# Start-up reordering (weight loads on a second queue, first-batch statistics earlier) and a finer hand-over from the FFN hidden split to the down projection

A Trainium2 kernel in raw Bass, reviewed for correctness before it was run.

## The reference

~~~python
import numpy as np
import jax
import jax.numpy as jnp
def _softmax(x, axis=-1):
    return jax.nn.softmax(x, axis=axis)
def _gelu(x):
    return jax.nn.gelu(x, approximate=True)
def _silu(x):
    return jax.nn.silu(x)
def _sigmoid(x):
    return jax.nn.sigmoid(x)
def _layernorm(x, axis=-1, eps=1e-05):
    m = jnp.mean(x, axis=axis, keepdims=True)
    v = jnp.var(x, axis=axis, keepdims=True)
    return (x - m) / jnp.sqrt(v + eps)
def _scatter_add(tgt, idx, src, axis=0):
    return tgt.at[idx].add(src)
def _segment_sum(src, seg, n):
    return jax.ops.segment_sum(src, seg, n)
kernel_name = 'mk_sandwich_d1_jaxref_r4_3d54b5'
def setup_inputs(seed: int=0):
    np.random.seed(seed)
    _w = jnp.asarray
    def _L0_attn_setup():
        import jax, jax.numpy as jnp
        import numpy as np
        D_M = 256
        D_K = 256
        D_V = 256
        key = jax.random.key(seed)
        k1, k2, k3 = jax.random.split(key, 3)
        t = jax.random.normal(k1, (4, 512, D_M), dtype=jnp.float32)
        W_qkv = jax.random.normal(k2, (2 * D_K + D_V, D_M), dtype=jnp.float32) * (1.0 / np.sqrt(D_M))
        b_qkv = jax.random.normal(k3, (2 * D_K + D_V,), dtype=jnp.float32) * 0.01
        return {'t': t, 'W_qkv': W_qkv, 'b_qkv': b_qkv}
    _L0_attn_in = _L0_attn_setup()
    def _L0_ffn_setup():
        import jax, jax.numpy as jnp
        import numpy as np
        DIM = 256
        HIDDEN = 768
        SCALE = 1.0 / 127.0
        def _dequant(w_int, dtype):
            return w_int.astype(dtype) * jnp.asarray(SCALE, dtype)
        key = jax.random.key(seed)
        k_x, k_g, k_u, k_d = jax.random.split(key, 4)
        x = jax.random.normal(k_x, (4, 512, DIM), dtype=jnp.float32)
        w_gate = jax.random.randint(k_g, (HIDDEN, DIM), -127, 128, dtype=jnp.int32)
        w_up = jax.random.randint(k_u, (HIDDEN, DIM), -127, 128, dtype=jnp.int32)
        w_down = jax.random.randint(k_d, (DIM, HIDDEN), -127, 128, dtype=jnp.int32)
        return {'x': x, 'w_gate': w_gate, 'w_up': w_up, 'w_down': w_down}
    _L0_ffn_in = _L0_ffn_setup()
    _d = {'L0_attn_t': _L0_attn_in['t'], 'L0_attn_W_qkv': _L0_attn_in['W_qkv'], 'L0_attn_b_qkv': _L0_attn_in['b_qkv'], 'L0_ffn_w_gate': _L0_ffn_in['w_gate'], 'L0_ffn_w_up': _L0_ffn_in['w_up'], 'L0_ffn_w_down': _L0_ffn_in['w_down']}
    _x0 = _d['L0_attn_t']
    _d['L0_attn_t'] = jax.random.normal(jax.random.fold_in(jax.random.key(seed), 1), (16, 1024, 256), dtype=_x0.dtype)
    del _x0
    return _d
def reference(L0_attn_t, L0_attn_W_qkv, L0_attn_b_qkv, L0_ffn_w_gate, L0_ffn_w_up, L0_ffn_w_down):
    def _L0_attn_ref(t, W_qkv, b_qkv):
        import jax, jax.numpy as jnp
        import numpy as np
        D_M = 256
        D_K = 256
        D_V = 256
        qkv = jnp.einsum('bnd,ed->bne', t, W_qkv) + b_qkv
        Q = qkv[:, :, :D_K]
        K = qkv[:, :, D_K:2 * D_K]
        V = qkv[:, :, 2 * D_K:]
        scores = jnp.einsum('bqd,bkd->bqk', Q, K) / jnp.sqrt(jnp.float32(D_K)).astype(Q.dtype)
        attn = jax.nn.softmax(scores, axis=-1)
        return jnp.einsum('bqk,bkv->bqv', attn, V)
    def _L0_ffn_ref(x, w_gate, w_up, w_down):
        import jax, jax.numpy as jnp
        import numpy as np
        DIM = 256
        HIDDEN = 768
        SCALE = 1.0 / 127.0
        def _dequant(w_int, dtype):
            return w_int.astype(dtype) * jnp.asarray(SCALE, dtype)
        wg = _dequant(w_gate, x.dtype)
        wu = _dequant(w_up, x.dtype)
        wd = _dequant(w_down, x.dtype)
        gate = jnp.einsum('bsd,hd->bsh', x, wg)
        up = jnp.einsum('bsd,hd->bsh', x, wu)
        h = jax.nn.silu(gate) * up
        return jnp.einsum('bsh,dh->bsd', h, wd)
    x = L0_attn_t
    x = x + _layernorm(_L0_attn_ref(_layernorm(x, axis=-1), L0_attn_W_qkv, L0_attn_b_qkv), axis=-1)
    x = x + _layernorm(_L0_ffn_ref(_layernorm(x, axis=-1), L0_ffn_w_gate, L0_ffn_w_up, L0_ffn_w_down), axis=-1)
    return x
_drawn_inputs = setup_inputs
def setup_inputs(seed=0):
    import zlib
    import numpy as np
    out = dict(_drawn_inputs(seed))
    spreads = {}
    factors = {}
    for name, (base, spread) in spreads.items():
        noise = np.random.default_rng([zlib.crc32(name.encode()), seed]).standard_normal(out[name].shape)
        drawn = base * np.exp(spread * noise) if base else spread * noise
        out[name] = jnp.asarray(drawn.astype(out[name].dtype))
    for name, factor in factors.items():
        out[name] = (out[name] * factor).astype(out[name].dtype)
    return out
~~~

## The kernel before

This version passed the check below.

~~~python
import concourse.bass as bass
from concourse import mybir
from contextlib import ExitStack
B, N, D, F = 16, 1024, 256, 768
NT = N // 128
NC = F // 128
EPS = 1e-5
SCALE = 1.0 / 127.0
class Queues:
    def __init__(self):
        self.ops = {e: [] for e in ("pe", "act", "dve", "pool", "sp")}
        self.count = {}
    def put(self, engine, fn, waits=(), sig=None, step=1):
        got = None
        if sig is not None:
            self.count[sig] = self.count.get(sig, 0) + step
            got = (sig, self.count[sig])
        self.ops[engine].append((fn, [w for w in waits if w is not None], sig, step))
        return got
    def play(self, engine, handle, sems, part, seen, *args):
        for fn, waits, sig, step in part:
            for name, value in waits:
                if seen.get(name, 0) < value:
                    handle.wait_ge(sems[name], value)
                    seen[name] = value
            inst = fn(handle, *args)
            if sig is not None:
                inst.then_inc(sems[sig], step)
def sandwich(nc, x_d, wqkv_d, b_d, wg_d, wu_d, wd_d, out_d):
    f32 = mybir.dt.float32
    f32r = mybir.dt.float32r
    i32 = mybir.dt.int32
    ALU = mybir.AluOpType
    ACT = mybir.ActivationFunctionType
    AX = mybir.AxisListType
    ctx = ExitStack()
    with ctx:
        def sb(name, shape, dt=f32):
            return ctx.enter_context(nc.sbuf_tensor(name, shape, dt))
        def pb(name, shape):
            return ctx.enter_context(nc.psum_tensor(name, shape, f32))
        X = [sb(f"X{i}", [128, NT, D]) for i in range(2)]
        xh, xl = sb("xh", [128, NT, D], f32r), sb("xl", [128, NT, D], f32r)
        xTh, xTl = sb("xTh", [128, 2, N], f32r), sb("xTl", [128, 2, N], f32r)
        zTh, zTl = sb("zTh", [128, 2, N], f32r), sb("zTl", [128, 2, N], f32r)
        P = sb("P", [128, 3, N])
        PTh, PTl = sb("PTh", [128, NT, 512], f32r), sb("PTl", [128, NT, 512], f32r)
        oTh, oTl = sb("oTh", [128, 2, 512], f32r), sb("oTl", [128, 2, 512], f32r)
        yTh, yTl = sb("yTh", [128, 2, 512], f32r), sb("yTl", [128, 2, 512], f32r)
        xn = sb("xn", [128, NT, D])
        yt = sb("yt", [128, 4, D])
        yn = sb("yn", [128, 4, D])
        hf = sb("hf", [128, 3, 512])
        gs = sb("gs", [128, NC, D])
        ft = sb("ft", [128, 4, D])
        Ah, Al = sb("Ah", [128, 2, D], f32r), sb("Al", [128, 2, D], f32r)
        Vh, Vl = sb("Vh", [128, 2, D], f32r), sb("Vl", [128, 2, D], f32r)
        Gh, Gl = sb("Gh", [128, 2, F], f32r), sb("Gl", [128, 2, F], f32r)
        Uh, Ul = sb("Uh", [128, 2, F], f32r), sb("Ul", [128, 2, F], f32r)
        Wh, Wl = sb("Wh", [128, NC, D], f32r), sb("Wl", [128, NC, D], f32r)
        cb = sb("cb", [128, 2])
        bq = sb("bq", [128, 2])
        b1 = sb("b1", [1, 3 * D])
        bvb = sb("bvb", [128, D])
        one1 = sb("one1", [1, 128])
        ones = sb("ones", [128, 1])
        mhalf = sb("mhalf", [128, NT])
        ident = sb("ident", [128, 128])
        fl = sb("fl", [128, 8])
        flag = sb("flag", [1, 1], i32)
        st1, mv1, rs1 = sb("st1", [128, NT, 6]), sb("mv1", [128, NT, 2]), sb("rs1", [128, NT])
        st2, mv2, rs2 = sb("st2", [128, 4, 6]), sb("mv2", [128, 4, 2]), sb("rs2", [128, 4])
        st3, mv3, rs3 = sb("st3", [128, 4, 6]), sb("mv3", [128, 4, 2]), sb("rs3", [128, 4])
        st4, mv4, rs4 = sb("st4", [128, 4, 6]), sb("mv4", [128, 4, 2]), sb("rs4", [128, 4])
        nmx = sb("nmx", [128, 4])
        rsum = sb("rsum", [128, 8])
        rinv = sb("rinv", [128, 8])
        SB = [pb("S0", [128, 1024]), pb("S1", [128, 1024])]
        TB = [pb("T0", [128, 512]), pb("T1", [128, 512])]
        OB = [pb("O0", [128, 512]), pb("O1", [128, 512])]
        q = Queues()
        put = q.put
        sfree = [(), ()]
        tfree = [(), ()]
        ofree = [(), ()]
        tturn = [0]
        def tbank():
            i = tturn[0] % 2
            tturn[0] += 1
            return i
        def f(ap):
            return ap.bitcast(f32)
        def split(src, hi, lo, ready, after=(), bias=None):
            if bias is None:
                h = put("act", lambda e: e.activation(hi, src, ACT.Copy), [ready, *after], "a_hi")
                l = put("dve", lambda e: e.tensor_tensor(out=lo, in0=src, in1=f(hi), op=ALU.subtract),
                        [ready, h, *after], "v_lo")
            else:
                h = put("act", lambda e: e.activation(hi, src, ACT.Identity, bias=bias), [ready, *after], "a_hi")
                l = put("dve", lambda e: e.scalar_tensor_tensor(out=lo, in0=src, scalar=bias, in1=f(hi),
                                                               op0=ALU.add, op1=ALU.subtract),
                        [ready, h, *after], "v_lo")
            return h, l
        def mm3(pe, out, pairs, start=True, stop=True):
            terms = []
            for sh, sl, mh, ml in pairs:
                terms += [(sh, mh), (sh, ml), (sl, mh)]
            for i, (s, m) in enumerate(terms):
                last = pe.matmul(out, s, m, start=(start and i == 0), stop=(stop and i == len(terms) - 1))
            return last
        wq_s = X[1][:, 0:6, :]
        stage = [gs[:, 0:4, :], gs[:, 4:6, :], ft[:, :, :], hf[:, 0, :].rearrange("p (c d) -> p c d", d=D)]
        d_t = [yt[:, 0:3, :].rearrange("p a b -> p (a b)"), yn[:, 0:3, :].rearrange("p a b -> p (a b)")]
        l_w = put("sp", lambda e: e.dma_start(wq_s, wqkv_d.rearrange("(c p) d -> p c d", p=128)), (), "d_wqkv", 16)
        l_b = put("sp", lambda e: e.dma_start(b1[:, :], b_d.rearrange("(a n) -> a n", a=1)), (), "d_bias", 16)
        loads = {}
        def load_x(b, after=()):
            loads[b] = put("sp", lambda e: e.dma_start(X[b % 2][:, :, :], x_d[b, :, :].rearrange("(p t) d -> p t d", t=NT)),
                           after, f"d_x{b % 2}", 16)
        load_x(0)
        for w, (dram, name) in enumerate(((wg_d, "d_g"), (wu_d, "d_u"))):
            for n, (c0, c1) in enumerate(((0, 4), (4, 6))):
                l = put("sp", lambda e, w=w, n=n, c0=c0, c1=c1, dram=dram: e.dma_start(
                    stage[2 * w + n].bitcast(i32), dram[c0 * 128:c1 * 128, :].rearrange("(c p) d -> p c d", p=128)), (), name, 16)
            if w == 0:
                l_g = l
        l_u = l
        for i in range(2):
            l_d = put("sp", lambda e, i=i: e.dma_start(d_t[i].bitcast(i32), wd_d[i * 128:(i + 1) * 128, :]), (), "d_d", 16)
        c_id = put("pool", lambda e: e.memset(ident[:, :], 0.0), (), "p_const")
        c_id = put("pool", lambda e: e.affine_select(out=ident[:, :], in_=ident[:, :], compare_op=ALU.not_equal,
                                                     fill=1.0, base=0, pattern=[[-1, 128]], channel_multiplier=1),
                   [c_id], "p_const")
        c_on = put("pool", lambda e: e.memset(ones[:, :], 1.0), (), "p_const")
        c_on = put("pool", lambda e: e.memset(one1[:, :], 1.0), (), "p_const")
        c_on = put("pool", lambda e: e.memset(mhalf[:, :], -0.5), (), "p_const")
        for di in range(2):
            k = tbank()
            m = put("pe", lambda e, di=di, k=k, **_: [
                e.matmul(TB[k][:, 0:D], wq_s[:, c, di * 128:(di + 1) * 128], wq_s[:, 2 + c, :],
                         start=(c == 0), stop=(c == 1)) for c in range(2)][-1],
                    [l_w, *tfree[k]], "t_w")
            h = put("act", lambda e, di=di, k=k: e.activation(Ah[:, di, :], TB[k][:, 0:D], ACT.Copy, scale=1.0 / 16), [m], "a_hi")
            l = put("dve", lambda e, di=di, k=k: e.scalar_tensor_tensor(
                out=Al[:, di, :], in0=TB[k][:, 0:D], scalar=1.0 / 16, in1=f(Ah[:, di, :]),
                op0=ALU.mult, op1=ALU.subtract), [m, h], "v_lo")
            tfree[k] = (h, l)
        A_ok = (h, l)
        k = tbank()
        for c in range(2):
            m = put("pe", lambda e, c=c, k=k, **_: e.matmul(TB[k][:, c:c + 1], b1[0:1, c * 128:(c + 1) * 128], one1[0:1, 0:1],
                                                            start=True, stop=True), [l_b, c_on, *tfree[k]], "t_w")
        v0 = put("dve", lambda e, k=k: e.tensor_copy(bq[:, :], TB[k][:, 0:2]), [m], "v_w")
        tfree[k] = (v0,)
        k = tbank()
        for dj in range(2):
            m = put("pe", lambda e, dj=dj, k=k, **_: [
                e.matmul(TB[k][:, dj:dj + 1], wq_s[:, 2 + c, dj * 128:(dj + 1) * 128], bq[:, c:c + 1],
                         start=(c == 0), stop=(c == 1)) for c in range(2)][-1],
                    [l_w, v0, *tfree[k]], "t_w")
        m = put("pe", lambda e, k=k, **_: e.matmul(TB[k][:, 256:512], one1[0:1, :], b1[0:1, 2 * D:3 * D], start=True, stop=True),
                [c_on], "t_w")
        v1 = put("dve", lambda e, k=k: e.tensor_scalar(cb[:, :], TB[k][:, 0:2], scalar1=1.0 / 16, scalar2=None, op0=ALU.mult),
                 [m], "v_w")
        v2 = put("dve", lambda e, k=k: e.tensor_copy(bvb[:, :], TB[k][:, 256:512]), [m], "v_w")
        tfree[k] = (v2,)
        bias_ok = v2
        def transposed(blocks, out_h, out_l, ready, after=(), bank=None):
            if bank is None:
                k = tbank()
                ps, free = TB[k], tfree[k]
            else:
                k, ps, free = None, *bank
            n = len(blocks)
            m = put("pe", lambda e, **_: [
                e.transpose(ps[:, j * 128:(j + 1) * 128], blk, ident[:, :]) for j, blk in enumerate(blocks)][-1],
                    [*ready, *free], "t_tr")
            src = ps[:, 0:n * 128]
            if len(out_h.shape) == 3:
                src = src.rearrange("p (a b) -> p a b", a=out_h.shape[1])
            h, l = split(src, out_h, out_l, m, after)
            if bank is None:
                tfree[k] = (h, l)
            return m, (h, l)
        for di in range(2):
            _, V_ok = transposed([wq_s[:, 4 + c, di * 128:(di + 1) * 128] for c in range(2)],
                                 Vh[:, di, :], Vl[:, di, :], [l_w, c_id])
        w_end = V_ok
        def norm_stats(srcs, st, mv, ts, waits, after):
            got = [put("dve", lambda e, s=s, t=t: e.bn_stats(st[:, t, :], s), w, "v_st") for s, t, w in zip(srcs, ts, waits)]
            for t, a, w in zip(ts, got, after):
                m = put("dve", lambda e, t=t: e.bn_aggr(mv[:, t, :], st[:, t, :]), [a, w], "v_mv")
            return m
        def inv_std(rs, mv, eps, waits, sig):
            a = put("pool", lambda e: e.tensor_scalar(rs, mv, scalar1=eps, scalar2=None, op0=ALU.add), waits, sig)
            return put("pool", lambda e: e.tensor_tensor(out=rs, in0=rs, in1=mhalf[:, 0:rs.shape[1]], op=ALU.pow),
                       [a, c_on], sig)
        last = {}
        def stats1(b):
            X_ = X[b % 2]
            m = norm_stats([X_[:, t, :] for t in range(NT)], st1, mv1, range(NT), [[loads[b]]] * NT,
                           [last.get(f"xn{t}") for t in range(NT)])
            last["rs1"] = inv_std(rs1[:, :], mv1[:, :, 1], EPS, [m], "p_rs1")
        def xnorm(b):
            X_ = X[b % 2]
            for t in range(NT):
                last[f"xn{t}"] = put("dve", lambda e, t=t: e.tensor_scalar(
                    xn[:, t, :], X_[:, t, :], scalar1=mv1[:, t, 0:1], scalar2=rs1[:, t:t + 1],
                    op0=ALU.subtract, op1=ALU.mult), [last["rs1"], last.get(f"xl{t}"), last.get("xT_pe")], "v_xn")
            last["xnorm_of"] = {**last.get("xnorm_of", {}), b: last[f"xn{NT - 1}"]}
        def xsplit(b, ts):
            for t in ts:
                h = put("act", lambda e, t=t: e.activation(xh[:, t, :], xn[:, t, :], ACT.Copy),
                        [last[f"xn{t}"], last.get("PV")], "a_xh")
                last[f"xl{t}"] = put("pool", lambda e, t=t: e.tensor_tensor(
                    out=xl[:, t, :], in0=xn[:, t, :], in1=f(xh[:, t, :]), op=ALU.subtract), [h, last.get("PV")], "p_xl")
            last["xhat"] = last[f"xl{ts[-1]}"]
        def xtrans(b, t, bank=None):
            last["xT_pe"], last[f"xT{t // 4}"] = transposed(
                [xn[:, t + j, d * 128:(d + 1) * 128] for d in range(2) for j in range(2)],
                xTh[:, :, t * 128:(t + 2) * 128], xTl[:, :, t * 128:(t + 2) * 128],
                [last[f"xn{t + 1}"], c_id], [last.get("S")], bank)
        def zproj(b, g):
            for dj in range(2):
                k = tbank()
                m = put("pe", lambda e, k=k, dj=dj, **_: mm3(e, TB[k][:, :], [
                    (Ah[:, di, dj * 128:(dj + 1) * 128], Al[:, di, dj * 128:(dj + 1) * 128],
                     xTh[:, di, g * 512:(g + 1) * 512], xTl[:, di, g * 512:(g + 1) * 512]) for di in range(2)]),
                        [*A_ok, *last[f"xT{g}"], *tfree[k]], "t_z")
                h, l = split(TB[k][:, :], zTh[:, dj, g * 512:(g + 1) * 512], zTl[:, dj, g * 512:(g + 1) * 512],
                             m, [bias_ok, last.get("S")], bias=cb[:, dj:dj + 1])
                tfree[k] = (h, l)
            last[f"z{g}"] = (h, l)
        def scores(b, g, t):
            i = (4 * g + t)
            k, col = i % 2, i * 128
            m = None
            for half in range(2):
                m = put("pe", lambda e, half=half, **_: mm3(e, SB[k][:, half * 512:(half + 1) * 512], [
                    (zTh[:, dj, col:col + 128], zTl[:, dj, col:col + 128],
                     xTh[:, dj, half * 512:(half + 1) * 512], xTl[:, dj, half * 512:(half + 1) * 512]) for dj in range(2)]),
                        [*last[f"z{g}"], *last[f"xT{half}"], *sfree[k]], "t_S")
            last["S"] = m
            c = i % 4
            x = put("dve", lambda e: e.tensor_reduce(nmx[:, c:c + 1], SB[k][:, :], axis=AX.X, op=ALU.max, negate=True),
                    [m, last.get(f"exp{c}")], "v_max")
            last[f"max{i}"] = x
            last[f"Sm{i}"] = m
        def expo(b, g, t):
            i = 4 * g + t
            k, c, pbuf = i % 2, i % 4, i % 3
            e_ = put("act", lambda e: e.activation(P[:, pbuf, :], SB[k][:, :], ACT.Exp, bias=nmx[:, c:c + 1],
                                                  accum_out=rsum[:, i:i + 1]),
                     [last[f"max{i}"], last.get(f"PT{pbuf}"), last.get("wprep"), last.get(f"rinv{g}")], "a_exp")
            sfree[k] = (e_,)
            last[f"exp{c}"] = e_
            last[f"e{i}"] = e_
        def ptrans(b, g, t):
            i = 4 * g + t
            pbuf = i % 3
            for half in range(2):
                m, ok = transposed([P[:, pbuf, (4 * half + j) * 128:(4 * half + j + 1) * 128] for j in range(4)],
                                   PTh[:, 4 * half:4 * half + 4, t * 128:(t + 1) * 128],
                                   PTl[:, 4 * half:4 * half + 4, t * 128:(t + 1) * 128],
                                   [last[f"e{i}"]], [last.get("PV"), last.get("DN")])
                last[f"PTok{half}"] = ok
            last[f"PT{pbuf}"] = m
        def pv(b, g, between=None):
            last[f"rinv{g}"] = put("dve", lambda e: e.reciprocal(rinv[:, 4 * g:4 * g + 4], rsum[:, 4 * g:4 * g + 4]),
                                   [last[f"e{4 * g + 3}"], last.get(f"Y{g}")], "v_rinv")
            for dh in range(2):
                for q0 in range(0, NT, 4):
                    if between:
                        between(2 * dh + q0 // 4)
                    m = put("pe", lambda e, dh=dh, q0=q0, **_: mm3(e, OB[dh][:, :], [
                        (xh[:, kt, dh * 128:(dh + 1) * 128], xl[:, kt, dh * 128:(dh + 1) * 128],
                         PTh[:, kt, :], PTl[:, kt, :]) for kt in range(q0, q0 + 4)], q0 == 0, q0 == 4),
                            [*last[f"PTok{q0 // 4}"], last["xhat"], *ofree[dh]], "t_PV")
                last[f"PVm{dh}"] = m
            last["PV"] = m
        def pv_out(b, g, dhs=(0, 1)):
            for dh in dhs:
                h, l = split(OB[dh][:, :], oTh[:, dh, :], oTl[:, dh, :], last[f"PVm{dh}"], [last.get("Yp")])
                ofree[dh] = (h, l)
                last["oT"] = (h, l)
        def ymm(b, g, ts, banks, between=None):
            todo = []
            for t0 in ts[::2]:
                pair = []
                for t in (t0, t0 + 1):
                    if t == 3 and between:
                        between()
                    out, free, setfree = banks(t)
                    m = put("pe", lambda e, t=t, out=out, **_: mm3(e, out, [
                        (oTh[:, dh, t * 128:(t + 1) * 128], oTl[:, dh, t * 128:(t + 1) * 128],
                         Vh[:, dh, :], Vl[:, dh, :]) for dh in range(2)]),
                            [*last["oT"], *V_ok, *free], "t_Y")
                    pair.append((t, out))
                last["Yp"] = m
                todo.append((m, pair, setfree))
            last["Ytodo"] = todo
        def after_y(b, g):
            X_ = X[b % 2]
            for m, pair, setfree in last["Ytodo"]:
                ys = []
                for t, out in pair:
                    i = 4 * g + t
                    ys.append(put("dve", lambda e, t=t, i=i, out=out: e.scalar_tensor_tensor(
                        out=yt[:, t, :], in0=out, scalar=rinv[:, i:i + 1], in1=bvb[:, :], op0=ALU.mult, op1=ALU.add),
                            [m, last[f"rinv{g}"], last.get(f"yadd{t}"), last.get("wprep"), bias_ok], "v_y"))
                last[f"Y{g}"] = ys[-1]
                setfree(ys[-1])
                ts = [t for t, _ in pair]
                mv = norm_stats([yt[:, t, :] for t in ts], st2, mv2, ts, [[y] for y in ys], [last.get(f"yadd{t}") for t in ts])
                yield
            r = inv_std(rs2[:, :], mv2[:, :, 1], EPS, [mv], "p_rs2")
            yield
            for t in range(4):
                i = 4 * g + t
                n = put("dve", lambda e, t=t: e.tensor_scalar(
                    yt[:, t, :], yt[:, t, :], scalar1=mv2[:, t, 0:1], scalar2=rs2[:, t:t + 1],
                    op0=ALU.subtract, op1=ALU.mult), [r], "v_yn")
                last[f"yadd{t}"] = put("pool", lambda e, t=t, i=i: e.tensor_tensor(
                    out=X_[:, i, :], in0=X_[:, i, :], in1=yt[:, t, :], op=ALU.add),
                    [n, last["xnorm_of"][b]], "p_x2")
                if t == 1:
                    yield
            yield
            for t0 in (0, 2):
                ts = (t0, t0 + 1)
                mv = norm_stats([X_[:, 4 * g + t, :] for t in ts], st3, mv3, ts, [[last[f"yadd{t}"]] for t in ts],
                                [last.get(f"yn{t}") for t in ts])
                yield
            r = inv_std(rs3[:, :], mv3[:, :, 1], EPS, [mv], "p_rs3")
            yield
            for t in range(4):
                i = 4 * g + t
                last[f"yn{t}"] = put("dve", lambda e, t=t, i=i: e.tensor_scalar(
                    yn[:, t, :], X_[:, i, :], scalar1=mv3[:, t, 0:1], scalar2=rs3[:, t:t + 1],
                    op0=ALU.subtract, op1=ALU.mult), [r, last.get(f"ynT{t}")], "v_yn2")
                if t == 1:
                    yield
        def ytrans(b, g, banks=(None, None)):
            for t in (1, 3):
                m, ok = transposed(
                    [yn[:, t - 1, 0:128], yn[:, t, 0:128], yn[:, t - 1, 128:256], yn[:, t, 128:256]],
                    yTh[:, :, (t - 1) * 128:(t + 1) * 128], yTl[:, :, (t - 1) * 128:(t + 1) * 128],
                    [last[f"yn{t}"]], [last.get("GU")], banks[t // 2])
                last[f"ynT{t}"] = last[f"ynT{t - 1}"] = m
            last["yT"] = ok
        def ffn_mm(e, out, three, pairs, start=True, stop=True):
            terms = []
            for (sh, sl), (mh, ml), weights_move in pairs:
                terms += [(sh, mh)]
                terms += [(sl, mh)] if weights_move or three else []
                terms += [(sh, ml)] if three or not weights_move else []
            for i, (s, m) in enumerate(terms):
                last_ = e.matmul(out, s, m, start=(start and i == 0), stop=(stop and i == len(terms) - 1))
            return last_
        def gate_up(b, g, c):
            k, r = c % 2, c % 3
            for n, (wh, wl) in enumerate(((Gh, Gl), (Uh, Ul))):
                m = put("pe", lambda e, three, n=n, wh=wh, wl=wl: ffn_mm(e, SB[k][:, n * 512:(n + 1) * 512], three, [
                    ((wh[:, di, c * 128:(c + 1) * 128], wl[:, di, c * 128:(c + 1) * 128]),
                     (yTh[:, di, :], yTl[:, di, :]), False) for di in range(2)]),
                        [*last["yT"], *sfree[k]], "t_GU")
                if n == 0:
                    s = put("act", lambda e: e.activation(hf[:, r, :], SB[k][:, 0:512], ACT.Silu, scale=SCALE),
                            [m, last.get("wprep"), last.get(f"hl{r}"), last.get(f"hh{r}")], "a_silu")
            last["GU"] = m
            p = put("dve", lambda e: e.scalar_tensor_tensor(out=hf[:, r, :], in0=SB[k][:, 512:1024], scalar=SCALE,
                                                            in1=hf[:, r, :], op0=ALU.mult, op1=ALU.mult), [m, s], "v_h")
            sfree[k] = (s, p)
            last[f"p{c}"] = p
            for d in ([c - 1] if c else []) + ([c] if c == NC - 1 else []):
                hsplit(d)
        def hsplit(c):
            r, p = c % 3, last[f"p{c}"]
            hh = put("act", lambda e: e.activation(PTh[:, c, :], hf[:, r, :], ACT.Copy),
                     [p, last["PV"], last.get("DN")], "a_hh")
            hl = put("pool", lambda e: e.tensor_tensor(out=PTl[:, c, :], in0=hf[:, r, :], in1=f(PTh[:, c, :]), op=ALU.subtract),
                     [p, hh, last["PV"], last.get("DN")], "p_hl")
            last[f"hh{r}"], last[f"hl{r}"] = hh, hl
            last[f"hT{c}"] = (hh, hl)
        def down(b, g, between=None):
            X_ = X[b % 2]
            done, outs = [], {}
            for t in range(4):
                if t == 2 and between:
                    between()
                k = t // 2
                out = OB[k][:, (t % 2) * 256:(t % 2) * 256 + 256]
                for c0, c1 in ((0, NC - 1), (NC - 1, NC)):
                    m = put("pe", lambda e, three, t=t, out=out, c0=c0, c1=c1: ffn_mm(e, out, three, [
                        ((PTh[:, c, t * 128:(t + 1) * 128], PTl[:, c, t * 128:(t + 1) * 128]),
                         (Wh[:, c, :], Wl[:, c, :]), True) for c in range(c0, c1)], c0 == 0, c1 == NC),
                            [*last[f"hT{c1 - 1}"], *ofree[k]], "t_DN")
                last["DN"] = m
                outs[t] = out
                if t % 2 == 0:
                    continue
                ts = (t - 1, t)
                mv = norm_stats([outs[u] for u in ts], st4, mv4, ts, [[m]] * 2, [last.get(f"fn{u}") for u in ts])
                r = inv_std(rs4[:, t - 1:t + 1], mv4[:, t - 1:t + 1, 1], EPS * 127.0 * 127.0, [mv, last.get(f"fn{t}")], "p_rs4")
                done += [(m, r, outs[u]) for u in ts]
            last["down"] = (b, g, done)
        def down_end():
            b, g, done = last["down"]
            X_ = X[b % 2]
            for t in range(4):
                i, k = 4 * g + t, t // 2
                m, r, out = done[t]
                n = put("dve", lambda e, t=t, out=out: e.tensor_scalar(
                    ft[:, t, :], out, scalar1=mv4[:, t, 0:1], scalar2=rs4[:, t:t + 1],
                    op0=ALU.subtract, op1=ALU.mult), [m, r, last.get(f"fadd{t}")], "v_f")
                last[f"fn{t}"] = n
                a = put("pool", lambda e, t=t, i=i: e.tensor_tensor(out=X_[:, i, :], in0=X_[:, i, :], in1=ft[:, t, :], op=ALU.add),
                        [n], "p_out")
                last[f"fadd{t}"] = a
                if t % 2 == 1:
                    ofree[k] = (n,)
            o = put("sp", lambda e: e.dma_start(out_d[b, :, :].rearrange("(p t) d -> p t d", t=NT)[:, 4 * g:4 * g + 4, :],
                                               X_[:, 4 * g:4 * g + 4, :]), [a], f"d_out{b % 2}", 16)
            last[f"out{b % 2}"] = o
        def t_banks():
            pair = {}
            def banks(t):
                if t % 2 == 0:
                    pair["k"] = tbank()
                    free = tfree[pair["k"]]
                else:
                    free = ()
                k = pair["k"]
                def setfree(y):
                    tfree[k] = (y,)
                return TB[k][:, (t % 2) * 256:(t % 2) * 256 + 256], free, setfree
            return banks
        def s_half(k, j):
            return SB[k][:, j * 512:(j + 1) * 512], sfree[k]
        def s_used(k, readers):
            sfree[k] = (*sfree[k], *readers)
        def s_banks(k):
            first, ys = sfree[k], []
            def banks(t):
                def setfree(y):
                    ys.append(y)
                    sfree[k] = tuple(ys)
                return SB[k][:, t * 256:(t + 1) * 256], first, setfree
            return banks
        stats1(0)
        xnorm(0)
        for t in range(0, NT, 2):
            xtrans(0, t)
        zproj(0, 0)
        zproj(0, 1)
        def ffn_weights():
            cv = []
            for n in range(4):
                cv.append(put("dve", lambda e, n=n: e.tensor_copy(stage[n], stage[n].bitcast(i32)), [(l_g, l_u)[n // 2]], "v_w"))
            for i in range(2):
                cd = put("dve", lambda e, i=i: e.tensor_copy(d_t[i], d_t[i].bitcast(i32)), [l_d], "v_w")
            yield
            for w, (h_, l_) in enumerate(((Gh, Gl), (Uh, Ul))):
                for c0, c1 in ((0, 4), (4, 6)):
                    src = stage[2 * w + c0 // 4]
                    for di in range(2):
                        m, w_ok = transposed([src[:, c - c0, di * 128:(di + 1) * 128] for c in range(c0, c1)],
                                             h_[:, di, c0 * 128:c1 * 128], l_[:, di, c0 * 128:c1 * 128],
                                             [cv[2 * w + c0 // 4], c_id])
                        yield
            for c0 in range(0, NC, 2):
                m, w_ok = transposed([d_t[j % 2][:, (c0 + j // 2) * 128:(c0 + j // 2 + 1) * 128] for j in range(4)],
                                     Wh[:, c0:c0 + 2, :], Wl[:, c0:c0 + 2, :], [cd, c_id])
                yield
            last["wprep"] = m
            for n, w in enumerate((Gl, Ul, Wl)):
                r = put("dve", lambda e, n=n, w=w: e.tensor_reduce(fl[:, n:n + 1], f(w[:, :, :]), axis=AX.XY, op=ALU.max,
                                                                   apply_absolute_value=True), [*w_ok], "v_w")
            r = put("dve", lambda e: e.tensor_reduce(fl[:, 3:4], fl[:, 0:3], axis=AX.X, op=ALU.max), [r], "v_w")
            r = put("dve", lambda e: e.tensor_scalar(fl[:, 4:5], fl[:, 3:4], scalar1=0.0, scalar2=None, op0=ALU.not_equal), [r], "v_w")
            last["fl"] = r
        def ffn_flag():
            k = tbank()
            m = put("pe", lambda e, k=k, **_: e.matmul(TB[k][0:1, 0:1], fl[:, 4:5], ones[:, 0:1], start=True, stop=True),
                    [last["fl"], c_on, *tfree[k]], "t_w")
            last["flag"] = put("dve", lambda e, k=k: e.tensor_copy(flag[0:1, 0:1], TB[k][0:1, 0:1]), [m], "v_w")
            tfree[k] = (last["flag"],)
        load_x(1, [w_end[0]])
        prep = ffn_weights()
        def step(side, n=1):
            for _ in range(n):
                next(side, None)
        for b in range(B):
            more = b + 1 < B
            scores(b, 0, 0)
            if b:
                down(b - 1, 1)
            expo(b, 0, 0)
            xsplit(b, (0, 1))
            for t in (1, 2, 3):
                scores(b, 0, t)
                ptrans(b, 0, t - 1)
                expo(b, 0, t)
                if t == 1 and b:
                    down_end()
                    if more:
                        load_x(b + 1, [last[f"out{(b + 1) % 2}"]])
                xsplit(b, (2 * t, 2 * t + 1))
            scores(b, 1, 0)
            ptrans(b, 0, 3)
            expo(b, 1, 0)
            scores(b, 1, 1)
            expo(b, 1, 1)
            if b:
                pv(b, 0)
            else:
                pv(b, 0, between=lambda n: step(prep, (1, 3, 3, 3)[n]))
                step(prep, 99)
            if more:
                stats1(b + 1)
                xnorm(b + 1)
            pv_out(b, 0)
            if b == 0:
                ffn_flag()
                n_prologue = len(q.ops["pe"])
            ptrans(b, 1, 0)
            scores(b, 1, 2)
            ptrans(b, 1, 1)
            expo(b, 1, 2)
            scores(b, 1, 3)
            ptrans(b, 1, 2)
            expo(b, 1, 3)
            ymm(b, 0, range(4), s_banks(0), between=lambda: ptrans(b, 1, 3))
            side = after_y(b, 0)
            if more:
                xtrans(b + 1, 0, s_half(1, 0))
                xtrans(b + 1, 2, s_half(1, 1))
                s_used(1, last["xT0"])
            step(side, 4)
            def read_first(n):
                if n == 2:
                    pv_out(b, 1, (0,))
                    step(side, 4)
            pv(b, 1, between=read_first)
            pv_out(b, 1, (1,))
            step(side, 99)
            if more:
                zproj(b + 1, 0)
            ytrans(b, 0, (s_half(0, 0), s_half(0, 1)))
            s_used(0, last["yT"])
            if more:
                xtrans(b + 1, 4, s_half(1, 0))
                xtrans(b + 1, 6, s_half(1, 1))
                s_used(1, last["xT1"])
            ymm(b, 1, range(4), t_banks())
            side = after_y(b, 1)
            for c, n in enumerate((1, 1, 1, 2, 1, 2)):
                gate_up(b, 0, c)
                step(side, n)
            if more:
                zproj(b + 1, 1)
            step(side, 99)
            down(b, 0, between=lambda: ytrans(b, 1))
            for c in range(NC):
                gate_up(b, 1, c)
                if c == 0:
                    down_end()
        down(B - 1, 1)
        down_end()
        sems = {n: ctx.enter_context(nc.semaphore(n)) for n in q.count}
        block = ctx.enter_context(nc.Block())
        @block.sync
        def _(e):
            q.play("sp", e, sems, q.ops["sp"], {})
            for s in ("d_out0", "d_out1"):
                e.wait_ge(sems[s], q.count[s])
        @block.gpsimd
        def _(e):
            q.play("pool", e, sems, q.ops["pool"], {})
        @block.scalar
        def _(e):
            q.play("act", e, sems, q.ops["act"], {})
        @block.vector
        def _(e):
            q.play("dve", e, sems, q.ops["dve"], {})
        @block.tensor
        def _(e):
            def run(part, seen, three):
                for fn, waits, sig, step in part:
                    for name, value in waits:
                        if seen.get(name, 0) < value:
                            e.wait_ge(sems[name], value)
                            seen[name] = value
                    inst = fn(e, three=three)
                    if sig is not None:
                        inst.then_inc(sems[sig], step)
            seen = {}
            run(q.ops["pe"][:n_prologue], seen, None)
            e.wait_ge(sems[last["flag"][0]], last["flag"][1])
            wide = e.value_load(flag[0:1, 0:1], min_val=0, max_val=128)
            with e.If(wide == 0):
                run(q.ops["pe"][n_prologue:], dict(seen), False)
            with e.Else():
                run(q.ops["pe"][n_prologue:], dict(seen), True)
_INS = ["L0_attn_t", "L0_attn_W_qkv", "L0_attn_b_qkv", "L0_ffn_w_gate", "L0_ffn_w_up", "L0_ffn_w_down"]
def kernel(**inputs):
    import numpy as _np
    import concourse.bacc as _bacc
    from concourse import mybir as _mybir
    from concourse.bass_utils import run_bass_kernel_spmd as _run
    nc = _bacc.Bacc("TRN2", target_bir_lowering=False, num_devices=1)
    arrays, args = {}, []
    for name in _INS:
        a = _np.ascontiguousarray(inputs[name])
        arrays[f"in_{name}"] = a
        args.append(nc.dram_tensor(f"in_{name}", a.shape, _mybir.dt.from_np(a.dtype), kind="ExternalInput").ap())
    out = nc.dram_tensor("out_x", (B, N, D), _mybir.dt.float32, kind="ExternalOutput").ap()
    sandwich(nc, *args, out)
    r = _run(nc, [arrays], core_ids=[0])
    return r.results[0]["out_x"]
~~~

## The change

The change shortens the prologue and the tail of each FFN half. The QKV weight and bias loads move to the Activation queue so that the first batch's load is issued at once on SP, and the statistics of batch 0 run before the weight products. The low parts of the last two hidden chunks are computed on the Vector engine instead of Pool. The down projection is cut into three pieces, so that it can start on chunks 0–3 while chunks 4 and 5 are still being split. One step of the post-attention side work is pulled ahead of the gate/up loop.

~~~diff
--- before.py
+++ after.py
@@ -110,10 +110,10 @@
             return last
         wq_s = X[1][:, 0:6, :]
         stage = [gs[:, 0:4, :], gs[:, 4:6, :], ft[:, :, :], hf[:, 0, :].rearrange("p (c d) -> p c d", d=D)]
         d_t = [yt[:, 0:3, :].rearrange("p a b -> p (a b)"), yn[:, 0:3, :].rearrange("p a b -> p (a b)")]
-        l_w = put("sp", lambda e: e.dma_start(wq_s, wqkv_d.rearrange("(c p) d -> p c d", p=128)), (), "d_wqkv", 16)
-        l_b = put("sp", lambda e: e.dma_start(b1[:, :], b_d.rearrange("(a n) -> a n", a=1)), (), "d_bias", 16)
+        l_w = put("act", lambda e: e.dma_start(wq_s, wqkv_d.rearrange("(c p) d -> p c d", p=128)), (), "d_wqkv", 16)
+        l_b = put("act", lambda e: e.dma_start(b1[:, :], b_d.rearrange("(a n) -> a n", a=1)), (), "d_bias", 16)
         loads = {}
         def load_x(b, after=()):
             loads[b] = put("sp", lambda e: e.dma_start(X[b % 2][:, :, :], x_d[b, :, :].rearrange("(p t) d -> p t d", t=NT)),
                            after, f"d_x{b % 2}", 16)
@@ -133,8 +133,24 @@
                    [c_id], "p_const")
         c_on = put("pool", lambda e: e.memset(ones[:, :], 1.0), (), "p_const")
         c_on = put("pool", lambda e: e.memset(one1[:, :], 1.0), (), "p_const")
         c_on = put("pool", lambda e: e.memset(mhalf[:, :], -0.5), (), "p_const")
+        last = {}
+        def norm_stats(srcs, st, mv, ts, waits, after):
+            got = [put("dve", lambda e, s=s, t=t: e.bn_stats(st[:, t, :], s), w, "v_st") for s, t, w in zip(srcs, ts, waits)]
+            for t, a, w in zip(ts, got, after):
+                m = put("dve", lambda e, t=t: e.bn_aggr(mv[:, t, :], st[:, t, :]), [a, w], "v_mv")
+            return m
+        def inv_std(rs, mv, eps, waits, sig):
+            a = put("pool", lambda e: e.tensor_scalar(rs, mv, scalar1=eps, scalar2=None, op0=ALU.add), waits, sig)
+            return put("pool", lambda e: e.tensor_tensor(out=rs, in0=rs, in1=mhalf[:, 0:rs.shape[1]], op=ALU.pow),
+                       [a, c_on], sig)
+        def stats1(b):
+            X_ = X[b % 2]
+            m = norm_stats([X_[:, t, :] for t in range(NT)], st1, mv1, range(NT), [[loads[b]]] * NT,
+                           [last.get(f"xn{t}") for t in range(NT)])
+            last["rs1"] = inv_std(rs1[:, :], mv1[:, :, 1], EPS, [m], "p_rs1")
+        stats1(0)
         for di in range(2):
             k = tbank()
             m = put("pe", lambda e, di=di, k=k, **_: [
                 e.matmul(TB[k][:, 0:D], wq_s[:, c, di * 128:(di + 1) * 128], wq_s[:, 2 + c, :],
@@ -185,23 +201,8 @@
         for di in range(2):
             _, V_ok = transposed([wq_s[:, 4 + c, di * 128:(di + 1) * 128] for c in range(2)],
                                  Vh[:, di, :], Vl[:, di, :], [l_w, c_id])
         w_end = V_ok
-        def norm_stats(srcs, st, mv, ts, waits, after):
-            got = [put("dve", lambda e, s=s, t=t: e.bn_stats(st[:, t, :], s), w, "v_st") for s, t, w in zip(srcs, ts, waits)]
-            for t, a, w in zip(ts, got, after):
-                m = put("dve", lambda e, t=t: e.bn_aggr(mv[:, t, :], st[:, t, :]), [a, w], "v_mv")
-            return m
-        def inv_std(rs, mv, eps, waits, sig):
-            a = put("pool", lambda e: e.tensor_scalar(rs, mv, scalar1=eps, scalar2=None, op0=ALU.add), waits, sig)
-            return put("pool", lambda e: e.tensor_tensor(out=rs, in0=rs, in1=mhalf[:, 0:rs.shape[1]], op=ALU.pow),
-                       [a, c_on], sig)
-        last = {}
-        def stats1(b):
-            X_ = X[b % 2]
-            m = norm_stats([X_[:, t, :] for t in range(NT)], st1, mv1, range(NT), [[loads[b]]] * NT,
-                           [last.get(f"xn{t}") for t in range(NT)])
-            last["rs1"] = inv_std(rs1[:, :], mv1[:, :, 1], EPS, [m], "p_rs1")
         def xnorm(b):
             X_ = X[b % 2]
             for t in range(NT):
                 last[f"xn{t}"] = put("dve", lambda e, t=t: e.tensor_scalar(
@@ -377,10 +378,11 @@
         def hsplit(c):
             r, p = c % 3, last[f"p{c}"]
             hh = put("act", lambda e: e.activation(PTh[:, c, :], hf[:, r, :], ACT.Copy),
                      [p, last["PV"], last.get("DN")], "a_hh")
-            hl = put("pool", lambda e: e.tensor_tensor(out=PTl[:, c, :], in0=hf[:, r, :], in1=f(PTh[:, c, :]), op=ALU.subtract),
-                     [p, hh, last["PV"], last.get("DN")], "p_hl")
+            eng = "dve" if c >= NC - 2 else "pool"
+            hl = put(eng, lambda e: e.tensor_tensor(out=PTl[:, c, :], in0=hf[:, r, :], in1=f(PTh[:, c, :]), op=ALU.subtract),
+                     [p, hh, last["PV"], last.get("DN")], "v_hl" if eng == "dve" else "p_hl")
             last[f"hh{r}"], last[f"hl{r}"] = hh, hl
             last[f"hT{c}"] = (hh, hl)
         def down(b, g, between=None):
             X_ = X[b % 2]
@@ -389,9 +391,9 @@
                 if t == 2 and between:
                     between()
                 k = t // 2
                 out = OB[k][:, (t % 2) * 256:(t % 2) * 256 + 256]
-                for c0, c1 in ((0, NC - 1), (NC - 1, NC)):
+                for c0, c1 in ((0, NC - 2), (NC - 2, NC - 1), (NC - 1, NC)):
                     m = put("pe", lambda e, three, t=t, out=out, c0=c0, c1=c1: ffn_mm(e, out, three, [
                         ((PTh[:, c, t * 128:(t + 1) * 128], PTl[:, c, t * 128:(t + 1) * 128]),
                          (Wh[:, c, :], Wl[:, c, :]), True) for c in range(c0, c1)], c0 == 0, c1 == NC),
                             [*last[f"hT{c1 - 1}"], *ofree[k]], "t_DN")
@@ -446,9 +448,8 @@
                     ys.append(y)
                     sfree[k] = tuple(ys)
                 return SB[k][:, t * 256:(t + 1) * 256], first, setfree
             return banks
-        stats1(0)
         xnorm(0)
         for t in range(0, NT, 2):
             xtrans(0, t)
         zproj(0, 0)
@@ -553,9 +554,10 @@
                 xtrans(b + 1, 6, s_half(1, 1))
                 s_used(1, last["xT1"])
             ymm(b, 1, range(4), t_banks())
             side = after_y(b, 1)
-            for c, n in enumerate((1, 1, 1, 2, 1, 2)):
+            step(side)
+            for c, n in enumerate((1, 1, 1, 2, 1, 1)):
                 gate_up(b, 0, c)
                 step(side, n)
             if more:
                 zproj(b + 1, 1)
~~~

## The check

The check is the build for the chip, then a run in the instruction-level simulator with its race detector on. The run must end, and the outputs must be finite and agree with the reference within bounds. The ways it can end:

A. it passes
B. a data race: two accesses to the same memory (SBUF, PSUM or DRAM) that nothing orders, a PSUM bank conflict among them
C. a semaphore race: a wait that different increments can meet, or an increment or clear that is not ordered with a wait and can change what the wait sees
D. deadlock or hang: instructions wait on each other for ever, whether the build finds the cycle, the simulator stops, or the run times out
E. NaN or inf turns up in an output or on the way
F. wrong values: finite, but they differ from the reference by more than the check allows
G. a read of memory that was never written or still holds another tile's data, or an access out of bounds
H. the build refuses the kernel: no space, an operand or instruction that the hardware rules do not allow, or a check of the builder such as low-precision accumulation
I. the chip stops the program with an error

## The review, before the run

**Low parts on DVE (`hsplit`).** This is the riskiest edit because it changes the writer of `PTl[:, 4:6, :]`.
- The new op waits on `[p, hh, last["PV"], last.get("DN")]`. Its own-engine input `hf` is therefore fenced by `v_h`, `PTh` by `a_hh`, and earlier PE readers of `PTl` by `t_PV` and `t_DN`.
- It signals `v_hl`, which only DVE increments. `p_hl` stays Pool-only. No semaphore gains a second incrementer, so in-order counts keep their meaning.

**Readers in `down`.** The pieces are now (0,4), (4,5) and (5,6), each waiting on `last[f"hT{c1 - 1}"]`.
- Piece 1 waits on hT3. Chunks 0–3 are all on Pool, so `p_hl` at hl3 implies hl0–hl2, and `a_hh` at hh3 implies hh0–hh2.
- Piece 2 waits on hh4 and hl4 by `v_hl`. Piece 3 waits on hh5 and hl5.
- Had the cut stayed at `NC - 1`, hT4 would be a `v_hl` token and would say nothing about Pool's chunks 0–3. The extra cut closes that.
- `start` is true only for `c0 == 0` at its first term, and `stop` only for `c1 == NC`. The middle piece has neither, so one accumulation group per `t` remains.
- No other PE work enters a group, because `between()` runs before t = 2 begins.
- `t_DN` now counts 16·2·4·3 = 384 rather than 256. Waits use tokens recorded by `put`, so they follow. `v_lo` already goes past 500.

**Reuse of `hf`.** Slots are c % 3. The next half's silu at r = 0 waits for chunk 3 (`p_hl`), r = 1 for chunk 4 and r = 2 for chunk 5 (both `v_hl`), through `last[f"hl{r}"]` and `last[f"hh{r}"]`. This is safe.

**Later writers of `PTh`/`PTl`.** `ptrans` waits on PV and DN. DN's last matmul follows every hT wait on PE, so both Pool and DVE writes are behind it.

**Pool order that might have been lost.** The `X_` addition in `down_end` follows `yadd` through DVE. DVE `bn_stats` waits `p_x2`, and the later `v_f` op gates Pool. Pool's former hl4 and hl5 took no part.

**Deadlock.** Every wait names a token made by an earlier `put`, so the host order is a valid linear order for all queues. At chunk 5, DVE has p5, hl4, hl5 and ACT has silu5, hh4, hh5. hl5 needs hh5, which needs p5, and there is no cycle.

**Side steps.** `after_y` yields nine times. The loop formerly advanced it 8 times, and now it is 1 + 7 = 8 before `zproj(b+1, 1)` and `step(side, 99)`.
- The first segment reads the T banks after the pair's `t_Y` token.
- Both `setfree` calls happen before the next `tbank()`.
- `yt` is still guarded by `yadd{t}` and `wprep`.

**Early `stats1(0)`.**
- `loads[0]`, `mhalf`/`c_on` and `last` all exist by then, and the old `last = {}` is removed, so nothing is wiped.
- st1, mv1 and rs1 have no other writer before `xnorm(0)`, which waits on `last["rs1"]`.
- DVE now waits for x0 before forming `Al`. That is only latency.

**Loads on ACT.** The Trainium skill's "DMA: Bandwidth & Descriptors" page names SP and ACT as the HWDGE issuers for plain copies.
- Increments remain 16 on `d_wqkv` and `d_bias`, one DMA each.
- `wq_s` aliases `X[1]`, now written from two queues. The order is d_wqkv → PE reads → last V transpose (`t_tr`) → `a_hi` → `load_x(1, [w_end[0]])`. The overwrite never relied on queue order.

**Numerics and operands.** The DVE subtract into a float32r tile has the same form as the one in `split`, all operands start at partition 0, and the arithmetic is the same fp32 subtraction.

The place that deserves the least trust is the mixed Pool/DVE ownership of `PTl`, and the tokens above cover each chunk.

A 93%, B 3%, C 1%, D 1%, E 0%, F 1%, G 0%, H 1%, I 0%.

Forecast: A.

## The result

The version passed the check.

## An earlier try

An earlier version of this change failed with a data race:

~~~text
RaceCondition: Single-core race (core 0)
READ(PTl) without proper synchronization with prior op WRITE(PTl) which is Pool instruction #40, but this READ is only synchronized with Pool instructions through #37.
Prior Instruction I-233 :  PL TensorTensor wait:S[a_hh]>=4 out=[dt.float32r@PTl_set+1536:[[4096, 128], [1, 512]]] in=[dt.float32@hf_set:[[1536, 128], [1, 512]], dt.float32@PTh_set+1536:[[4096, 128], [1, 512]]] op=AluOpType.subtract  update:S[p_hl]++1
Current Instruction I-11552 :  PE Matmult out=[dt.float32@O0_set:[[512, 128], [1, 256]]] in=[dt.float32r@Wh_set+768:[[1536, 128], [1, 256]], dt.float32r@PTl_set+1536:[[4096, 128], [1, 128]]] start_tensor_calc=False stop_tensor_calc=False tile_size=(128, 128) tile_position=(0, 0) 
~~~

From that version to this one:

~~~diff
--- before.py
+++ after.py
@@ -111,8 +111,8 @@
         wq_s = X[1][:, 0:6, :]
         stage = [gs[:, 0:4, :], gs[:, 4:6, :], ft[:, :, :], hf[:, 0, :].rearrange("p (c d) -> p c d", d=D)]
         d_t = [yt[:, 0:3, :].rearrange("p a b -> p (a b)"), yn[:, 0:3, :].rearrange("p a b -> p (a b)")]
-        l_w = put("sp", lambda e: e.dma_start(wq_s, wqkv_d.rearrange("(c p) d -> p c d", p=128)), (), "d_wqkv", 16)
-        l_b = put("sp", lambda e: e.dma_start(b1[:, :], b_d.rearrange("(a n) -> a n", a=1)), (), "d_bias", 16)
+        l_w = put("act", lambda e: e.dma_start(wq_s, wqkv_d.rearrange("(c p) d -> p c d", p=128)), (), "d_wqkv", 16)
+        l_b = put("act", lambda e: e.dma_start(b1[:, :], b_d.rearrange("(a n) -> a n", a=1)), (), "d_bias", 16)
         loads = {}
         def load_x(b, after=()):
             loads[b] = put("sp", lambda e: e.dma_start(X[b % 2][:, :, :], x_d[b, :, :].rearrange("(p t) d -> p t d", t=NT)),
@@ -134,6 +134,22 @@
         c_on = put("pool", lambda e: e.memset(ones[:, :], 1.0), (), "p_const")
         c_on = put("pool", lambda e: e.memset(one1[:, :], 1.0), (), "p_const")
         c_on = put("pool", lambda e: e.memset(mhalf[:, :], -0.5), (), "p_const")
+        last = {}
+        def norm_stats(srcs, st, mv, ts, waits, after):
+            got = [put("dve", lambda e, s=s, t=t: e.bn_stats(st[:, t, :], s), w, "v_st") for s, t, w in zip(srcs, ts, waits)]
+            for t, a, w in zip(ts, got, after):
+                m = put("dve", lambda e, t=t: e.bn_aggr(mv[:, t, :], st[:, t, :]), [a, w], "v_mv")
+            return m
+        def inv_std(rs, mv, eps, waits, sig):
+            a = put("pool", lambda e: e.tensor_scalar(rs, mv, scalar1=eps, scalar2=None, op0=ALU.add), waits, sig)
+            return put("pool", lambda e: e.tensor_tensor(out=rs, in0=rs, in1=mhalf[:, 0:rs.shape[1]], op=ALU.pow),
+                       [a, c_on], sig)
+        def stats1(b):
+            X_ = X[b % 2]
+            m = norm_stats([X_[:, t, :] for t in range(NT)], st1, mv1, range(NT), [[loads[b]]] * NT,
+                           [last.get(f"xn{t}") for t in range(NT)])
+            last["rs1"] = inv_std(rs1[:, :], mv1[:, :, 1], EPS, [m], "p_rs1")
+        stats1(0)
         for di in range(2):
             k = tbank()
             m = put("pe", lambda e, di=di, k=k, **_: [
@@ -186,21 +202,6 @@
             _, V_ok = transposed([wq_s[:, 4 + c, di * 128:(di + 1) * 128] for c in range(2)],
                                  Vh[:, di, :], Vl[:, di, :], [l_w, c_id])
         w_end = V_ok
-        def norm_stats(srcs, st, mv, ts, waits, after):
-            got = [put("dve", lambda e, s=s, t=t: e.bn_stats(st[:, t, :], s), w, "v_st") for s, t, w in zip(srcs, ts, waits)]
-            for t, a, w in zip(ts, got, after):
-                m = put("dve", lambda e, t=t: e.bn_aggr(mv[:, t, :], st[:, t, :]), [a, w], "v_mv")
-            return m
-        def inv_std(rs, mv, eps, waits, sig):
-            a = put("pool", lambda e: e.tensor_scalar(rs, mv, scalar1=eps, scalar2=None, op0=ALU.add), waits, sig)
-            return put("pool", lambda e: e.tensor_tensor(out=rs, in0=rs, in1=mhalf[:, 0:rs.shape[1]], op=ALU.pow),
-                       [a, c_on], sig)
-        last = {}
-        def stats1(b):
-            X_ = X[b % 2]
-            m = norm_stats([X_[:, t, :] for t in range(NT)], st1, mv1, range(NT), [[loads[b]]] * NT,
-                           [last.get(f"xn{t}") for t in range(NT)])
-            last["rs1"] = inv_std(rs1[:, :], mv1[:, :, 1], EPS, [m], "p_rs1")
         def xnorm(b):
             X_ = X[b % 2]
             for t in range(NT):
@@ -391,7 +392,7 @@
                     between()
                 k = t // 2
                 out = OB[k][:, (t % 2) * 256:(t % 2) * 256 + 256]
-                for c0, c1 in ((0, NC - 1), (NC - 1, NC)):
+                for c0, c1 in ((0, NC - 2), (NC - 2, NC - 1), (NC - 1, NC)):
                     m = put("pe", lambda e, three, t=t, out=out, c0=c0, c1=c1: ffn_mm(e, out, three, [
                         ((PTh[:, c, t * 128:(t + 1) * 128], PTl[:, c, t * 128:(t + 1) * 128]),
                          (Wh[:, c, :], Wl[:, c, :]), True) for c in range(c0, c1)], c0 == 0, c1 == NC),
@@ -448,7 +449,6 @@
                     sfree[k] = tuple(ys)
                 return SB[k][:, t * 256:(t + 1) * 256], first, setfree
             return banks
-        stats1(0)
         xnorm(0)
         for t in range(0, NT, 2):
             xtrans(0, t)
@@ -555,7 +555,8 @@
                 s_used(1, last["xT1"])
             ymm(b, 1, range(4), t_banks())
             side = after_y(b, 1)
-            for c, n in enumerate((1, 1, 1, 2, 1, 2)):
+            step(side)
+            for c, n in enumerate((1, 1, 1, 2, 1, 1)):
                 gate_up(b, 0, c)
                 step(side, n)
             if more:
~~~

## Which parts matter

Each of these was run through the same check:

- the change without its part at lines 114 to 115 (from `l_w = put("sp", lambda e: e.dma_start(wq_s, wqkv_d.rearrange("(c p) d `) of the kernel before: passed the check

## Why

The place that decides the result is the hidden split's use of `PTl`, which now has two writers. In `hsplit`, `eng = "dve" if c >= NC - 2 else "pool"` gives chunks 0–3 to Pool, signalled by `p_hl`, and chunks 4 and 5 to DVE, signalled by `v_hl`. The Tensor engine reads all six in `down`, and for these chunks each piece waits only on the tokens of its last chunk, `*last[f"hT{c1 - 1}"]`.

Taken by itself, that wait covers a piece only while every chunk of the piece shares the signaller of its last chunk. The cut `((0, NC - 2), (NC - 2, NC - 1), (NC - 1, NC))` keeps it so:
- Piece (0, 4) waits for hl3 on `p_hl`. Pool issued hl0–hl2 earlier on the same counter.
- Pieces (4, 5) and (5, 6) hold one chunk each and wait for its own `v_hl` value.

The earlier try shows the slip. The diff from it has no `hsplit` hunk, so it already had the DVE split, but it kept the old cut `((0, NC - 1), (NC - 1, NC))`. Its first piece covered chunks 0–4 and waited on hT4, which is an `a_hh` and a `v_hl` value. The reported write is at `PTl_set+1536`, and 1536 / 512 = 3. Its wait `S[a_hh]>=4` is the fourth `hh`, which is chunk 3 of the first half of batch 0. So the Matmult read chunk 3 with no ordering against Pool's hl3.

Chunks 0–2 were covered by accident. In `gate_up`, silu 5 waits on `last.get(f"hl{r}")` with r = 2, which is hl2, and hh4 follows silu 5 on ACT. "Through #37" also fits a count from the code. With the old steps, four `p_x2` adds sit between hl2 and hl3. The statistics that DVE runs before hl4 wait for the second of them, which lies three Pool instructions before hl3 (#40).

The new side-step order would not repair the old cut. The statistics before hl4 now wait for the fourth add, which still precedes hl3 on Pool. That combination was not run.

Other places:
- **Accumulation.** `c0 == 0` and `c1 == NC` still give one start and one stop per `t`. A start on the middle piece would have made it overwrite the sum of chunks 0–3 (not run).
- **`hf` reuse.** `last[f"hh{r}"], last[f"hl{r}"] = hh, hl` records whichever engine's token applies, so the next silu waits on the right counter.
- **Next writer of `PTl`.** `ptrans` and `hsplit` wait on `last.get("DN")`, which follows every chunk wait on the Tensor engine.
- **Early statistics.** `last = {}` moved up with `stats1(0)`. A second `last = {}` left at the old place would have dropped `last["rs1"]`, and `xnorm(0)` would have failed on the missing key (not run).
- **Loads on the Activation queue.** `load_x(1, [w_end[0]])` orders the overwrite of `X[1]` after the weight reads. The version without this move also passed, so the result does not depend on it.

The evidence does not isolate the cut. The earlier try also lacked the load move, the early statistics and the step change. The trace and the code point to the cut, but a run with the cut alone is not shown. Nor is it shown which branch of `e.If(wide == 0)` the checked inputs took, or whether the kernel became faster.

## On a chip

The pass leaves open whether the move to DVE saves time: by the Trainium skill's page "SBUF — State Buffer", a VectorE instruction with two SBUF inputs, such as the new subtract, contends with a GpSimd instruction that reads SBUF. No chip run or timing is shown. The ordering itself rests on explicit semaphores in the code, and on each engine signalling its own work in order, since hl3's token also stands for hl0–hl2.

## The review in hindsight

The forecast was right, and the deciding step was in the `down` paragraph: "Had the cut stayed at `NC - 1`, hT4 would be a `v_hl` token and would say nothing about Pool's chunks 0–3. The extra cut closes that." The earlier try is that very case, and it failed with a race on chunk 3 of `PTl`. The review also named the mixed Pool/DVE ownership of `PTl` as the place deserving least trust.

One detail is overstated. With the old cut, hT4 did cover chunks 0–2 indirectly, because hh4 follows silu 5 on ACT and silu 5 waits for hl2 through the three-slot reuse of `hf`. By the code only chunk 3 was left uncovered, and chunk 3 is the one the tool reported. This does not affect the conclusion.

The review's argument that `load_x(1, [w_end[0]])` orders the reuse of `X[1]` whatever the load queue agrees with the run that left the queue move out.

## What to carry to other kernels

When some iterations of a producer loop move to another engine, find every consumer that waits only on the last iteration's token. By itself that wait covers the earlier ones only if they were computed on the same engine, which signals its own work in order. Split the consumer where the producer changes engine, or wait on the last token of each engine. Ordering that comes indirectly through buffer reuse may cover some chunks and miss one, as it missed chunk 3 here.
